# A change to a kernel

A Trainium2 kernel in raw Bass. Each change is traced through the code before it is run; then its result is given, and at the end why.

## The inputs

The reference program's inputs, by name, type and shape:

~~~text
x: float32 [32, 64, 128]
ctx_1024: float32 [32, 1601, 128]
L0_xattn_qkv_w: float32 [384, 128]
L0_xattn_qkv_b: float32 [384]
L0_xattn_sa_out_w: float32 [128, 128]
L0_xattn_sa_out_b: float32 [128]
L0_xattn_in_proj_w: float32 [384, 128]
L0_xattn_in_proj_b: float32 [384]
L0_xattn_mha_out_w: float32 [128, 128]
L0_xattn_mha_out_b: float32 [128]
L0_xattn_lin1_w: float32 [512, 128]
L0_xattn_lin1_b: float32 [512]
L0_xattn_lin2_w: float32 [128, 512]
L0_xattn_lin2_b: float32 [128]
L0_xattn_ln1_g: float32 [128]
L0_xattn_ln1_b: float32 [128]
L0_xattn_ln2_g: float32 [128]
L0_xattn_ln2_b: float32 [128]
L0_xattn_ln3_g: float32 [128]
L0_xattn_ln3_b: float32 [128]
L0_attn_wq: float32 [128, 128]
L0_attn_w_down: float32 [128, 64]
L0_attn_wk_up: float32 [64, 128]
L0_attn_wv_up: float32 [64, 128]
L0_attn_wo: float32 [128, 128]
L0_ffn_gate_weight: float32 [32, 128]
L0_ffn_e_score_correction_bias: float32 [32]
L0_ffn_experts_gate_up: float32 [32, 128, 128]
L0_ffn_experts_down: float32 [32, 128, 64]
L0_ffn_shared_gate_w: float32 [128, 128]
L0_ffn_shared_up_w: float32 [128, 128]
L0_ffn_shared_down_w: float32 [128, 128]
L1_xattn_W_Q: float32 [128, 128]
L1_xattn_b_Q: float32 [128]
L1_xattn_W_K: float32 [128, 128]
L1_xattn_b_K: float32 [128]
L1_xattn_W_V: float32 [128, 128]
L1_xattn_b_V: float32 [128]
L1_xattn_W_O: float32 [128, 128]
L1_xattn_b_O: float32 [128]
L1_attn_Wq: float32 [128, 128]
L1_attn_bq: float32 [128]
L1_attn_Wk: float32 [128, 128]
L1_attn_bk: float32 [128]
L1_attn_Wv: float32 [128, 128]
L1_attn_bv: float32 [128]
L1_attn_Wo: float32 [128, 128]
L1_attn_bo: float32 [128]
L1_attn_Ws1: float32 [128, 64]
L1_attn_bs1: float32 [64]
L1_attn_Ws2: float32 [64, 1]
L1_attn_bs2: float32 [1]
L1_ffn_W_in: float32 [2040, 128]
L1_ffn_b_in: float32 [2040]
L1_ffn_W_out: float32 [128, 2040]
~~~

## The kernel

This version passes the check below. Parts that the changes do not touch are left out, as marked.

~~~python
from contextlib import ExitStack
import numpy as np
import concourse.bass as bass
from concourse import mybir
ALU = mybir.AluOpType
ACT = mybir.ActivationFunctionType
AX = mybir.AxisListType
F32 = mybir.dt.float32
BF16 = mybir.dt.bfloat16
B, S, D, NK = 32, 64, 128, 1601
N = B * S
CH = 512
NC = N // CH
EPS = 1e-5
MASKED = -1e30
E, EI, TOPK, NG, TOPG = 32, 64, 6, 8, 4
GS = E // NG
ROUTE_SCALE = 2.5
TREES, NODES, INNER, LEAVES = 8, 255, 127, 128
FF = 512
SEL_K = 16
RAW = 96
ROWS = 98
TILE = 128
KTILES = [(t * TILE, min(TILE, NK - t * TILE)) for t in range(-(-NK // TILE))]
BIG = 3e38
SLOTS = 4
class Attention:
# ... lines 29 to 75 left out
    def merged(self, main, prep, keys):
        K, V, M, R = ([j for j in self.jobs if j[0] == k] for k in "KVMR")
# ... lines 78 to 80 left out
        n = self.NE
        parts = [[] for _ in range(n)]
        first, steps = FIRST, n - 1 - FIRST
        for i, v in enumerate(V):
            parts[i // 2 if self.H == 16 else i].append(v)
        for i, m in enumerate(M):
            parts[first + i * steps // len(M)].append(m)
        parts[n - 1].append(("Z", 0))
        out = [("S", 0)] if main else []
        for e in range(n):
# ... lines 91 to 94 left out
            if prep:
                out += parts[e]
            if keys and e == n - KSTEP:
                out += K
# ... lines 99 to 105 left out
FIRST, KSTEP = 2, 3
WORK = 3
def bank_plan(att):
    order = [s for s in att.merged(False, True, True) if s[0] in "KVMR"]
    count = [0] * WORK
    plan = {}
    for u in range(2):
        for j, job in enumerate(order):
            bank = (u * len(order) + j) % WORK
            plan[(u, job)] = (bank, count[bank], j)
            count[bank] += 1
    lead = [0] * WORK
    first = []
    for j in range(att.nk):
        bank = plan[(1, ("K", j))][0]
        first.append((bank, lead[bank]))
        lead[bank] += 1
    return plan, count, len(order), lead, first
XA0 = Attention("xa0", 8, True)
SA0 = Attention("sa0", 16, False, masked=True, values_k=64)
XA1 = Attention("xa1", 16, True)
SA1 = Attention("sa1", 16, False, masked=True)
W_PARTS = [("mean", 1), ("centre", D), ("ones", D), ("c_q", D), ("c_k", D), ("c_v", D), ("c_o", D), ("c_wq", D), ("bias", 64),
# ... lines 129 to 140 left out
W_COLS = _o
W_EARLY = W_AT["xa0_v"][0]
B_PARTS = [("ident16", D), ("tree", INNER + LEAVES + 1), ("hm2", 2), ("hm4", 4), ("krow", S), ("qrow", S)]
# ... lines 144 to 147 left out
B_COLS = _o
BIASES = ["c_bq", "c_bk", "c_bv", "c_bo", "g1", "b1", "bq0", "bk0", "bo0", "g2", "b2", "l1b0", "l1b1", "l1b2", "l1b3",
          "l2b", "g3", "b3", "bq1", "bk1", "bo1", "s_bq", "s_bk", "s_bo", "bs1", "bs2", "thr0", "thr1"]
BIAS_AT = {n: i for i, n in enumerate(BIASES)}
assert len(BIASES) <= 64
def kernel_body(nc, xT, ctxT, wpack, bpack, experts, picks, trees, outT):
    ctx = ExitStack()
    with ctx:
        def sb(name, shape, dt):
            return ctx.enter_context(nc.sbuf_tensor(name, shape, dt))
        sems = {}
        def sem(name):
            if name not in sems:
                sems[name] = ctx.enter_context(nc.semaphore(name))
            return sems[name]
        ps = ctx.enter_context(nc.psum_tensor("ps", [128, 8, 512], F32))
        W = sb("W", [128, W_COLS], F32)
        WB = sb("WB", [128, B_COLS], BF16)
        X = sb("X", [128, N], F32)
        T = sb("T", [128, N], F32)
        ABO = sb("ABO", [128, 10240], F32)
        A = ABO[:, 0:N]
        Bt = ABO[:, N:2 * N]
        C = sb("C", [128, N], F32)
        QS = sb("QS", [128, 4, N], BF16)
        HL = sb("HL", [128, 2, N], BF16)
        HLQ = ABO[:, 2 * N:3 * N].bitcast(BF16).rearrange("p (a n) -> p a n", a=2)
        CT = sb("CT", [128, 2, NK], F32)
        KST = sb("KST", [128, 2, 4, NK], BF16)
        KSA = KST[:, :, :, :].rearrange("p a g k -> p (a g k)")[:, 0:4 * N].rearrange("p (g n) -> p g n", g=4)
        KSS = sb("KSS", [128, 2, 4, S], BF16)
        V = sb("V", [128, 2, len(KTILES), 144], F32)
        QW = sb("QW", [128, 2, 16 * S], BF16)
        QSL = sb("QSL", [128, 2, 4, S], BF16)
        Pb = sb("Pb", [128, 2, 1024], F32)
        OE = sb("OE", [128, 2, 320], F32)
        MX = sb("MX", [128, 2, 32], F32)
        MG = sb("MG", [128, 2, 8], F32)
        MH = sb("MH", [128, 2, 8, 2], BF16)
        epst = sb("epst", [128, 1], F32)
        WARM = sb("WARM", [128, 1], F32)
        DEV = sb("DEV", [128, 16], F32)
        COL = sb("COL", [128, 16], F32)
        DEC = sb("DEC", [128, 2, CH], BF16)
        NSB = sb("NSB", [B, 2, S], BF16)
        def w(name, a=0, b=None, rows=128):
            o, n = W_AT[name]
            return W[0:rows, o + a:o + (n if b is None else b)]
        def wb(name, rows=128):
            o, n = B_AT[name]
            return WB[0:rows, o:o + n]
        def bias(name, rows=128):
            o = W_AT["bias"][0] + BIAS_AT[name]
            return W[0:rows, o:o + 1]
        def ck(t, c):
            return t[:, c * CH:(c + 1) * CH]
        def hi_bank(c):
            return ps[:, 4 + c, :]
        def lo_bank(c):
            return ps[:, c, :]
        def spread(role, eng, call, c, ready):
            diag_s, spread_s = sem("diag"), sem("spread")
            n = NC * call + c
            if role == "dve":
                eng.wait_ge(*ready)
                nc.vector.tensor_tensor(ck(C, c).rearrange("p (t q) -> p t q", t=4),
                                        w("ident").unsqueeze(1).broadcast_to([128, 4, 128]),
                                        COL[:, 4 * c:4 * c + 4].unsqueeze(2).broadcast_to([128, 4, 128]), ALU.mult
                                        ).then_inc(diag_s, 1)
            if role == "pe":
                eng.wait_ge(diag_s, n + 1)
                nc.tensor.matmul(hi_bank(c), w("ones"), ck(C, c), start=True, stop=True).then_inc(spread_s, 1)
            return spread_s, NC * call + 1
        def layernorm(role, eng, call, src, dst, ready, gain=None, shift=None):
            mean_s, xc_s, sq_s, var_s, sd_s, rc_s, scaled_s, out_s = (
                sem(f"ln_{k}") for k in ("mean", "centred", "square", "var", "dev", "recip", "scaled", "out"))
            n = call * NC
            rows = call + (call > 0)
            if role == "pe":
                for c in range(NC):
                    if ready is not None:
                        eng.wait_ge(ready[0], ready[1] + c)
                    nc.tensor.matmul(lo_bank(c), w("centre"), ck(src, c), start=True, stop=True).then_inc(mean_s, 1)
                for c in range(NC):
                    eng.wait_ge(sq_s, n + c + 1)
                    for i in range(4):
                        t = 4 * c + i
                        mm = nc.tensor.matmul(hi_bank(c // 2 * 2)[:, t % 8:t % 8 + 1], C[:, t * 128:(t + 1) * 128],
                                              w("mean", 0, 1), start=True, stop=True)
                    if c % 2:
                        mm.then_inc(var_s, 1)
            if role == "dve":
                for c in range(NC):
                    eng.wait_ge(mean_s, n + c + 1)
                    nc.vector.tensor_copy(ck(dst, c), lo_bank(c)).then_inc(xc_s, 1)
            if role == "act":
                nc.scalar.activation(WARM[:, :], epst[:, :], ACT.Sqrt)
                for c in range(NC):
                    eng.wait_ge(xc_s, n + c + 1)
                    nc.scalar.activation(ck(C, c), ck(dst, c), ACT.Square).then_inc(sq_s, 1)
            for h in range(2):
                if role == "act":
                    eng.wait_ge(var_s, 2 * call + h + 1)
                    nc.scalar.activation(DEV[:, 8 * h:8 * h + 8], hi_bank(2 * h)[:, 0:8], ACT.Sqrt, bias=epst[:, 0:1]
                                         ).then_inc(sd_s, 1)
                if role == "dve":
                    eng.wait_ge(sd_s, 2 * call + h + 1)
                    nc.vector.reciprocal(COL[:, 8 * h:8 * h + 8], DEV[:, 8 * h:8 * h + 8]).then_inc(rc_s, 1)
            for c in range(NC):
                spread_s, first = spread(role, eng, rows, c, (rc_s, 2 * call + c // 2 + 1))
            for c in range(NC):
                if role == "dve":
                    eng.wait_ge(xc_s, n + c + 1)
                    eng.wait_ge(spread_s, first + c)
                    if gain is None:
                        nc.vector.tensor_tensor(ck(dst, c), ck(dst, c), hi_bank(c), ALU.mult).then_inc(out_s, 1)
                    else:
                        nc.vector.scalar_tensor_tensor(ck(dst, c), ck(dst, c), bias(gain), hi_bank(c),
                                                       ALU.mult, ALU.mult).then_inc(scaled_s, 1)
                if role == "act" and gain is not None:
                    eng.wait_ge(scaled_s, n - NC + c + 1)
                    nc.scalar.activation(ck(dst, c), ck(dst, c), ACT.Identity, bias=bias(shift)).then_inc(out_s, 1)
            return out_s, n + 1
        def split_rows(role, eng, call, done, stacked, kind):
            stacked_s = sem("stacked")
            if role == "sp":
                eng.wait_ge(done[0], done[1] + NC - 1)
                order, parts = ((0, 0, 1), HLQ) if kind == "q" else ((0, 1, 0), HL)
                for g in range(4):
                    for p, part in enumerate(order):
                        eng.dma_start(stacked[32 * p:32 * p + 32, g, :],
                                      parts[32 * g:32 * g + 32, part, :]).then_inc(stacked_s, 16)
            return stacked_s, (call + 1) * 12 * 16
        def project_split(role, eng, call, weights, bname, ready, parts):
            pe_s, hi_s, lo_s = sem("proj_sum"), sem("proj_hi"), sem("proj_lo")
            n = call * NC
            for c in range(NC):
                if role == "pe":
                    eng.wait_ge(ready[0], ready[1] + c)
                    nc.tensor.matmul(lo_bank(c), weights, ck(T, c), start=True, stop=True).then_inc(pe_s, 1)
                if role == "act":
                    eng.wait_ge(pe_s, n + c + 1)
                    nc.scalar.activation(ck(parts[:, 0, :], c), lo_bank(c), ACT.Identity,
                                         bias=bias(bname)).then_inc(hi_s, 1)
                if role == "dve":
                    eng.wait_ge(hi_s, n + c + 1)
                    nc.vector.scalar_tensor_tensor(ck(parts[:, 1, :], c), lo_bank(c), bias(bname), ck(parts[:, 0, :], c),
                                                   ALU.add, ALU.subtract).then_inc(lo_s, 1)
            return lo_s, n + 1
        def load_context(role, eng, att, item):
            if role == "sp":
                eng.dma_start(CT[:, item, :], ctxT[item]).then_inc(sem(f"cross_ctx{item}"), 16)
        def attention(role, eng, att, part, inputs_ready, src=None, banks_ready=None):
            plan, per_pair, n_jobs, lead, first_keys = bank_plan(att)
            t = att.name
            kind = "cross" if att.cross else "self"
            W_, hg = att.W, att.hg
            Oall = (ABO[:, 6144:6144 + B * att.NO] if att.H == 8 else ABO[:, 0:B * att.NO]).rearrange(
                "p (b o) -> p b o", b=B)
            kst = KST if att.cross else KSS
            s_ctx = [sem(f"{kind}_ctx{i}") for i in range(2)]
            s_q = [sem(f"{kind}_q{i}") for i in range(2)]
            s_kst = [sem(f"{kind}_kst{i}") for i in range(2)]
            s_oout = [sem(f"{kind}_oout{i}") for i in range(2)]
            filled = sem(f"{kind}_filled")
            free = [sem(f"{kind}_free{i}") for i in range(WORK)]
            khi, mx, negm = sem(f"{kind}_khi"), sem(f"{kind}_mx"), sem(f"{kind}_negm")
            qbuilt, scores, exps, pv, oev = (sem(f"{kind}_{k}") for k in ("qbuilt", "scores", "exps", "pv", "oev"))
            ready = sem(f"{kind}_ready")
            kst_dmas = 12 if att.cross else 1
            rows = att.krows if att.masked else RAW
            counted = {}
            if att is SA1 or att is XA1:
                prev = XA0 if att.cross else SA0
                _, prev_pair, prev_jobs, _, _ = bank_plan(prev)
                for name, n in (("filled", prev_jobs), ("khi", prev.nk), ("mx", 2 if prev.cross else 1), ("negm", 1),
                                ("qbuilt", 1), ("scores", prev.NE), ("exps", prev.NE), ("pv", prev.NE), ("oev", 1)):
                    counted[f"{kind}_{name}"] = B * n
                for name, n in (("ctx", 1), ("q", 1), ("kst", kst_dmas), ("oout", 1)):
                    for i in range(2):
                        counted[f"{kind}_{name}{i}"] = B // 2 * 16 * n
                for i in range(WORK):
                    counted[f"{kind}_free{i}"] = B // 2 * prev_pair[i]
                counted[f"{kind}_ready"] = 1
            def base(s):
                return counted.get(s.name, 0)
            def settled(eng, role):
                eng.sem_inc(sem(f"{role}_settled"), 1)
            def half(b):
                if isinstance(b, int):
                    return b % 2, b // 2
                i, k = b
                return k % 2, i + k // 2
            def val(b):
                return b if isinstance(b, int) else b[0] * 2 + b[1]
            def cycle(b, job):
                if job[0] != "K":
                    return b
                return b - 1 if isinstance(b, int) else (b[0], b[1] - 1)
            def at_lead(b, job):
                return job[0] == "K" and isinstance(b, int) and b == 0
            def after_last_keys(b, job):
                return (att.cross and job[0] != "K" and isinstance(b, int) and b == B - 1
                        and plan[(0, job)][2] > plan[(0, ("K", 0))][2])
            def bank_of(b, job):
                if at_lead(b, job):
                    return first_keys[job[1]][0]
                return plan[(half(cycle(b, job))[0], job)][0]
            def filled_at(b, job):
                if at_lead(b, job):
                    return job[1] + 1
                c = cycle(b, job)
                keys = att.nk if after_last_keys(b, job) else 0
                return att.nk + val(c) * n_jobs + plan[(half(c)[0], job)][2] + 1 - keys
            def held_before(b, job):
                if at_lead(b, job):
                    return first_keys[job[1]][1]
                u, pair = half(cycle(b, job))
                bank, before, _ = plan[(u, job)]
                if after_last_keys(b, job):
                    before -= sum(plan[(u, ("K", j))][0] == bank for j in range(att.nk))
                return lead[bank] + pair * per_pair[bank] + before
            def freed_at(b, job):
                return held_before(b, job) + 1
            def is_first(b, n=1):
                return isinstance(b, int) and b < n
# ... lines 374 to 458 left out
            def act_step(main, prep, step):
# ... lines 460 to 478 left out
                if k == "K":
# ... lines 480 to 484 left out
                    eng.wait_ge(filled, base(filled) + filled_at(b, step))
                    nc.scalar.activation(HL[:, 0, c0:c0 + n], ps[:, 5 + bank_of(b, step), 0:n], ACT.Identity,
                                         bias=bias(f"bk{t[-1]}")).then_inc(khi, 1)
                if k == "R" and j == 0:
# ... lines 489 to 493 left out
            def dve_step(main, prep, step):
# ... lines 495 to 500 left out
                if k == "K":
                    c0, n = att.kchunks[j]
                    eng.wait_ge(khi, base(khi) + val(b) * len(att.kchunks) + j + 1)
                    nc.vector.scalar_tensor_tensor(HL[:, 1, c0:c0 + n], pb[:, 0:n], bias(f"bk{t[-1]}"),
                                                   HL[:, 0, c0:c0 + n], ALU.add, ALU.subtract).then_inc(free[bank], 1)
                if k == "V":
                    eng.wait_ge(filled, base(filled) + filled_at(b, step))
# ... lines 508 to 546 left out
            def pool_item(b):
                u, pair = half(b)
                eng.wait_ge(s_q[u], base(s_q[u]) + (pair + 1) * 16)
                if not is_first(b, 2):
                    eng.wait_ge(scores, base(scores) + (val(b) - 1) * att.NE)
                settled(eng, role)
                hm = wb("hm2" if hg == 2 else "hm4", rows=rows)
                out = QW[0:rows, u, 0:W_].rearrange("p (g h q) -> p g h q", g=4, h=hg)
                q4 = QSL[0:rows, u, :, :].unsqueeze(2).broadcast_to([rows, 4, hg, S])
                m4 = hm.unsqueeze(1).unsqueeze(3).broadcast_to([rows, 4, hg, S])
                nc.gpsimd.tensor_tensor(out, q4, m4, ALU.mult).then_inc(qbuilt, 1)
            def sp_context(b):
                u, pair = half(b)
                if not is_first(b, 2):
                    bb = b - 2 if isinstance(b, int) else (b[0] - 1, b[1])
                    last_v = ("V", len(att.vjobs) - 1)
                    eng.wait_ge(filled, base(filled) + filled_at(bb, last_v))
                    settled(eng, role)
                if not att.cross:
                    kk = att.values_k
                    eng.dma_start(CT[0:kk, u, 0:S], src[0:kk, bass.ds(val(b) * S, S)]).then_inc(s_ctx[u], 16)
                elif not is_first(b, 2):
                    eng.dma_start(CT[:, u, :], ctxT[val(b)]).then_inc(s_ctx[u], 16)
            def sp_queries(b):
                u, pair = half(b)
                if not is_first(b, 2):
                    eng.wait_ge(qbuilt, base(qbuilt) + val(b) - 1)
                    settled(eng, role)
                eng.dma_start(QSL[0:rows, u, :, :], QS[0:rows, :, bass.ds(val(b) * S, S)]).then_inc(s_q[u], 16)
            def sp_keys(b):
                u, pair = half(b)
                if not att.cross:
                    if not is_first(b, 2):
                        eng.wait_ge(scores, base(scores) + (val(b) - 1) * att.NE)
                        settled(eng, role)
                    eng.dma_start(KSS[0:rows, u, :, :], KSA[0:rows, :, bass.ds(val(b) * S, S)]).then_inc(s_kst[u], 16)
            def sp_stack(b):
                u, pair = half(b)
                if not is_first(b, 2):
                    eng.wait_ge(scores, base(scores) + (val(b) - 1) * att.NE)
                    settled(eng, role)
                for j in range(max(0, 4 - WORK), 4):
                    eng.wait_ge(free[bank_of(b, ("K", j))], base(free[bank_of(b, ("K", j))]) + freed_at(b, ("K", j)))
                    settled(eng, role)
                for p, part in enumerate((0, 1, 0)):
                    for g in range(4):
                        ins = eng.dma_start(KST[32 * p:32 * p + 32, u, g, :], HL[32 * g:32 * g + 32, part, 0:NK])
                        ins.then_inc(s_kst[u], 16)
            def sp_out(b):
                u, pair = half(b)
                eng.wait_ge(oev, base(oev) + val(b) + 1)
                settled(eng, role)
                eng.dma_start(Oall[:, val(b), :] if isinstance(b, int) else Oall[:, bass.ds(val(b), 1), :],
                              OE[:, u, 0:att.NO] if isinstance(b, int) else OE[:, u, 0:att.NO].unsqueeze(1)
                              ).then_inc(s_oout[u], 16)
            step_of = {"pe": pe_step, "act": act_step, "dve": dve_step}
            if part == "first" and att.cross:
                if role in step_of:
                    for j in range(att.nk):
                        step_of[role](None, 0, ("K", j))
                if role == "sp":
                    sp_stack(0)
                return None
            if part == "first":
                if role == "sp":
                    eng.wait_ge(*inputs_ready)
                    eng.wait_ge(sem("mask_rows"), 16 * (2 if att is SA0 else 2 + 8))
# ... lines 614 to 623 left out
            if role == "pe" and att is not SA1:
                eng.wait_ge(sem("ones_set"), 3)
            if role == "sp" or (role == "pool" and att.cross):
                eng.wait_ge(*inputs_ready)
            if role in step_of:
                f = step_of[role]
                def item(main, prep, keys):
                    for step in att.merged(main is not None, prep is not None, keys is not None):
                        f(main, keys if step[0] == "K" else prep, step)
# ... lines 633 to 640 left out
            if role == "pool":
# ... lines 642 to 644 left out
                with eng.Fori(1, B // 2) as i:
                    pool_item((i, 0))
                    pool_item((i, 1))
            if role == "sp":
                def sp_item(main, ahead):
                    if ahead is not None:
                        sp_context(ahead)
                        sp_queries(ahead)
                        if not is_first(ahead):
                            sp_stack(ahead)
                    if main is not None:
                        sp_out(main)
                def sp_self(main, ahead):
                    if ahead is not None:
                        sp_context(ahead)
                        sp_queries(ahead)
                    if main is not None:
                        sp_out(main)
                    if ahead is not None:
                        sp_keys(ahead)
# ... lines 665 to 688 left out
        def attention_out(role, eng, att, call, wname, den, bname, dst, residual):
# ... lines 690 to 695 left out
            nb = CH // S
            n = call * NC
            more = sum(att.blocks) - 2
            sel_before = NC * sum(sum(a.blocks) - 2 for a in (XA0, SA0, XA1)[:call])
            ms, quad = W_AT["m_sel"][0], W_AT["quad"][0]
            flat = CT[:, :, :].rearrange("p a n -> p (a n)")
            REC = flat[:, 0:CH]
            def own(c):
                return flat[:, (c + 1) * CH:(c + 2) * CH]
            def sel(r, c):
                return ck(C, c) if r == 0 else Pb[:, c // 2, c % 2 * CH:(c % 2 + 1) * CH]
            def bank(r, c):
                return lo_bank(c) if r == 0 else hi_bank(c)
            def block(r, h, c):
                return Oall[:, nb * c:nb * (c + 1), att.bases[r] + h * S:att.bases[r] + (h + 1) * S]
            def by_item(x):
                return x.rearrange("p (b q) -> p b q", b=nb)
            for c in range(NC):
                if role == "act":
                    if c == 0:
                        for s in s_oout:
# ... lines 717 to 741 left out
            if role == "dve":
                eng.wait_ge(den_s, n + NC)
                nc.vector.reciprocal(REC, ps[:, 4, :]).then_inc(rec_s, 1)
            if role == "act":
                eng.wait_ge(rec_s, call + 1)
                for c in range(NC):
                    nc.scalar.activation(own(c), REC, ACT.Copy, scale=W[:, quad + c:quad + c + 1]).then_inc(own_s, 1)
            def spread_heads(c):
                eng.wait_ge(own_s, n + c + 1)
                for r in range(2):
                    nc.tensor.matmul(bank(r, c), w(den, 64 + r * D, 64 + (r + 1) * D), own(c),
                                     start=True, stop=True).then_inc(spread_s, 1)
# ... lines 754 to 779 left out
        def diagonal_attention(role, eng, ready):
# ... lines 781 to 783 left out
            for c in range(NC):
                if role == "pe":
                    eng.wait_ge(ready[0], ready[1] + c)
                    nc.tensor.matmul(lo_bank(c), w("c_q"), ck(T, c), start=True, stop=True).then_inc(s["q"], 1)
                    nc.tensor.matmul(hi_bank(c), w("c_k"), ck(T, c), start=True, stop=True).then_inc(s["k"], 1)
                if role == "act":
                    eng.wait_ge(s["q"], c + 1)
                    nc.scalar.activation(ck(A, c), lo_bank(c), ACT.Identity, bias=bias("c_bq")).then_inc(s["qev"], 1)
# ... lines 792 to 796 left out
            for c in range(NC):
                if role == "pe":
# ... lines 799 to 804 left out
                    if c % 2:
                        mm.then_inc(s["s"], 1)
                if role == "act":
                    eng.wait_ge(s["v"], c + 1)
                    nc.scalar.activation(ck(Bt, c), lo_bank(c), ACT.Identity, bias=bias("c_bv")).then_inc(s["vev"], 1)
            for h in range(2):
                cols = slice(8 * h, 8 * h + 8)
                if role == "dve":
# ... lines 813 to 816 left out
                    nc.vector.scalar_tensor_tensor(COL[:, cols], hi_bank(2 * h)[:, 0:8], root, DEV[:, cols],
                                                   ALU.mult, ALU.subtract).then_inc(s["rel"], 1)
                if role == "act":
                    eng.wait_ge(s["rel"], h + 1)
                    nc.scalar.activation(COL[:, cols], COL[:, cols], ACT.Exp).then_inc(s["e"], 1)
# ... lines 822 to 844 left out
        def dense_ff(role, eng, ready):
            s = {k: sem(f"ff_{k}") for k in ("h", "relu", "y", "out")}
            nf = FF // D
            for f in range(nf + 1):
                for c in range(NC):
                    buf = Bt if f % 2 == 0 else C
                    if f < nf:
                        if role == "pe":
# ... lines 853 to 856 left out
                            nc.tensor.matmul(hi_bank(c), w("lin1", f * D, (f + 1) * D), ck(T, c),
                                             start=True, stop=True).then_inc(s["h"], 1)
                        if role == "act":
                            if f >= 2:
                                eng.wait_ge(s["y"], (f - 2) * NC + c + 1)
# ... lines 862 to 876 left out
        def add_to_stream(role, eng, ready):
            s = sem("l0_added")
            if role == "dve":
                for c in range(NC):
                    eng.wait_ge(ready[0], ready[1] + c)
                    nc.vector.tensor_tensor(ck(X, c), ck(X, c), ck(T, c), ALU.add).then_inc(s, 1)
            return s, 1
        def rotary(role, eng, call, wname, rows, srcT, ready, parts):
            s = {k: sem(f"rot_{k}") for k in ("pe", "cos", "sin", "rot", "hi", "lo")}
            n = call * NC
            o = W_AT["rope"][0]
            nb = CH // S
            for c in range(NC):
# ... lines 890 to 895 left out
                if role == "dve":
                    def tab(k):
                        return W[:, o + k * S:o + (k + 1) * S].unsqueeze(1).broadcast_to([128, nb, S])
                    eng.wait_ge(s["pe"], n + c + 1)
                    if call:
                        eng.wait_ge(s["lo"], c + 1)
                    nc.vector.tensor_tensor(ck(A, c).rearrange("p (b q) -> p b q", b=nb),
# ... lines 903 to 909 left out
                    nc.vector.tensor_tensor(ck(A, c), ck(A, c), ck(Bt, c), ALU.add).then_inc(s["rot"], 1)
                if role == "act":
                    eng.wait_ge(s["rot"], n + c + 1)
                    nc.scalar.activation(ck(parts[:, 0, :], c), ck(A, c), ACT.Copy).then_inc(s["hi"], 1)
                if role == "pool":
                    eng.wait_ge(s["hi"], n + c + 1)
                    nc.gpsimd.tensor_tensor(ck(parts[:, 1, :], c), ck(A, c), ck(parts[:, 0, :], c),
                                            ALU.subtract).then_inc(s["lo"], 1)
            return s["lo"], n + 1
        def moe_stage(role, eng, ready):
            s = {k: sem(f"moe_{k}") for k in ("logit", "score", "chain", "parts", "turned", "weights", "gu", "gate",
                                             "hid", "mid", "down", "out", "xhi", "xlo", "whi", "wlo")}
            NT = N // 128
            at = [0]
            def area(n):
                at[0] += n
                return ABO[:, at[0] - n:at[0]]
            SC = area(NT * E).rearrange("p (t e) -> p t e", t=NT)
            SFC = area(NT * E).rearrange("p (t e) -> p t e", t=NT)
            GSC = area(NT * 12).rearrange("p (t e) -> p t e", t=NT)
            GM8 = area(NT * 8).rearrange("p (t e) -> p t e", t=NT)
            GR = area(NT * 12).rearrange("p (t e) -> p t e", t=NT)
            GM = area(NT * 8).rearrange("p (t e) -> p t e", t=NT)
            MK = area(NT * 34).rearrange("p (t e) -> p t e", t=NT)
            MK8 = area(NT * 8).rearrange("p (t e) -> p t e", t=NT)
            MR = area(NT * 34).rearrange("p (t e) -> p t e", t=NT)
            TW = area(NT * E).rearrange("p (t e) -> p t e", t=NT)
            SM = area(NT)
            CBS = area(NT * E).bitcast(BF16).rearrange("p (t e) -> p t e", t=NT)
            CTT = HL[0:2 * E, 0, :]
            assert at[0] <= 2 * N
            XP = HLQ
            WP = ABO[:, 3 * N:3 * N + SLOTS * 2 * D].bitcast(BF16).rearrange("p (s a n) -> p s a n", s=SLOTS, a=2)
            if role == "pe":
# ... lines 944 to 948 left out
                mm.then_inc(s["logit"], 1)
            if role == "act":
                eng.wait_ge(s["logit"], 1)
                nc.scalar.activation(SC, ps[:, 0, :].rearrange("p (t e) -> p t e", t=NT), ACT.Sigmoid
# ... lines 953 to 961 left out
            if role == "dve":
                n = [0]
                def link(ins, wait=True):
                    n[0] += 1
                    ins.then_inc(s["chain"], 1)
                    if wait:
                        eng.wait_ge(s["chain"], n[0])
# ... lines 969 to 993 left out
                link(nc.vector.tensor_copy(CBS[:, :, 0:E], TW))
                nc.vector.tensor_tensor(CBS[:, :, E:2 * E], TW, CBS[:, :, 0:E], ALU.subtract).then_inc(s["parts"], 1)
            if role == "act":
                eng.wait_ge(s["turned"], 1)
                for i in range(2):
                    nc.scalar.activation(CTT[:, i * 1024:(i + 1) * 1024], ps[0:2 * E, 6 + i, :].bitcast(BF16), ACT.Copy
                                         ).then_inc(s["weights"], 1)
            NI = E // 2 + 1
            loads = [sem(f"moe_load{i}") for i in range(SLOTS)]
            def ew(item_slot, k):
                if item_slot is None:
                    return w("shared", k * D, (k + 1) * D)
                return CT[:, item_slot // 2, (item_slot % 2 * 3 + k) * D:(item_slot % 2 * 3 + k + 1) * D]
            def unit(sweep, item, cc):
                return (item + sweep * NI) * 2 + cc
            def up(sweep, item, slot, cc):
# ... lines 1010 to 1020 left out
                else:
                    if cc == 0:
                        eng.wait_ge(s["wlo"], sweep * (NI - 1) + item)
                    for k in range(2):
                        for i, (a, b) in enumerate(((0, 0), (1, 0), (0, 1))):
                            nc.tensor.matmul(ps[:, 2 + 2 * k + cc, :], WP[:, slot, a, k * D:(k + 1) * D],
                                             ck(XP[:, b, :], 2 * sweep + cc), start=(i == 0), stop=(i == 2))
                    mm = nc.tensor.matmul(ps[:, 6 + cc, :], HL[0:2 * E, 1, slot * 128:(slot + 1) * 128],
                                          ck(CTT, 2 * sweep + cc), start=True, stop=True)
                mm.then_inc(s["gu"], 1)
            def down(sweep, item, slot, cc, last=False):
                if slot is None and sweep:
                    eng.wait_ge(s["out"], cc + 1)
                eng.wait_ge(s["hid"], unit(sweep, item, cc) + 1)
                nc.tensor.matmul(ps[:, cc, :], ew(slot, 2), Pb[:, 1, cc * CH:(cc + 1) * CH],
                                 start=(slot is None), stop=last).then_inc(s["down"], 1)
            def pe_item(sweep, item, slot, prev, prev_slot):
                for cc in range(2):
                    up(sweep, item, slot, cc)
                    down(sweep, prev, prev_slot, cc)
            def raw(slot):
                return CT[:, slot // 2, slot % 2 * 3 * D:(slot % 2 * 3 + 2) * D]
            def act_parts(sweep, item, slot):
                if not isinstance(item, int) or item > SLOTS:
                    eng.wait_ge(s["down"], unit(sweep, item, 0) - 2 * SLOTS + 2)
                elif sweep:
                    eng.wait_ge(s["down"], unit(sweep, item, 0) - 2 * SLOTS)
                eng.wait_ge(loads[slot], (sweep * (NI - 1) * 32 // SLOTS) + ((item - 1 - slot) * (32 // SLOTS)) + 32)
                nc.scalar.activation(WP[:, slot, 0, :], raw(slot), ACT.Copy).then_inc(s["whi"], 1)
            def pool_parts(sweep, item, slot):
                eng.wait_ge(s["whi"], sweep * (NI - 1) + item)
                eng.sem_inc(sem("pool_settled"), 1)
                nc.gpsimd.tensor_tensor(WP[:, slot, 1, :], raw(slot), WP[:, slot, 0, :], ALU.subtract
                                        ).then_inc(s["wlo"], 1)
            def act_item(sweep, item):
                for cc in range(2):
                    eng.wait_ge(s["gu"], unit(sweep, item, cc) + 1)
                    nc.scalar.activation(Pb[:, 0, cc * CH:(cc + 1) * CH], ps[:, 2 + cc, :], ACT.Silu
                                         ).then_inc(s["gate"], 1)
            def dve_item(sweep, item, shared=False):
                for cc in range(2):
                    h = Pb[:, 1, cc * CH:(cc + 1) * CH]
                    eng.wait_ge(s["gate"], unit(sweep, item, cc) + 1)
                    if sweep or not (isinstance(item, int) and item == 0):
                        eng.wait_ge(s["down"], unit(sweep, item, cc) - 1)
                    ins = nc.vector.tensor_tensor(h, ps[:, 4 + cc, :], Pb[:, 0, cc * CH:(cc + 1) * CH], ALU.mult)
                    if not shared:
                        ins.then_inc(s["mid"], 1)
                        eng.wait_ge(s["mid"], unit(sweep, item, cc) + 1 - 2 * (sweep + 1))
                        ins = nc.vector.tensor_tensor(h, h, ps[:, 6 + cc, :], ALU.mult)
                    ins.then_inc(s["hid"], 1)
            def sp_item(sweep, item, slot):
                if not isinstance(item, int):
                    eng.wait_ge(s["down"], unit(sweep, item, 0) - 2 * SLOTS + 2)
                elif sweep:
                    eng.wait_ge(s["down"], unit(sweep, item, 0) - 2 * SLOTS)
                eng.dma_start(CT[:, slot // 2, slot % 2 * 3 * D:(slot % 2 + 1) * 3 * D], experts[item - 1]
                              ).then_inc(loads[slot], 16)
                eng.dma_start(HL[0:2 * E, 1, slot * 128:(slot + 1) * 128], picks[item - 1]).then_inc(loads[slot], 16)
            if role == "sp":
                eng.wait_ge(ready[0], ready[1])
            for sweep in range(2):
                if role == "pe":
                    up(sweep, 0, None, 0)
                    up(sweep, 0, None, 1)
                    if sweep == 0:
                        eng.wait_ge(s["parts"], 1)
                        for t in range(NT):
                            tr = nc.tensor.transpose(ps[0:2 * E, 6 + t // 8, :].bitcast(BF16)[:, t % 8 * 128:(t % 8 + 1) * 128],
# ... lines 1090 to 1097 left out
                    for cc in range(2):
                        down(sweep, NI - 1, SLOTS - 1, cc, last=True)
                if role == "act":
                    act_parts(sweep, 1, 0)
                    act_item(sweep, 0)
# ... lines 1103 to 1117 left out
                if role == "dve":
# ... lines 1119 to 1122 left out
                    for cc in range(2):
                        eng.wait_ge(s["down"], unit(sweep, NI - 1, cc) + 1)
                        x = ck(X, 2 * sweep + cc)
                        nc.vector.tensor_tensor(x, x, ps[:, cc, :], ALU.add).then_inc(s["out"], 1)
                if role == "sp":
                    for k in range(SLOTS):
                        sp_item(sweep, k + 1, k)
# ... lines 1130 to 1133 left out
        def tree_stage(role, eng, ready):
# ... lines 1135 to 1137 left out
            WOFF = (0, INNER, NODES, NODES + D, NODES + 2 * D)
            TCOLS = WOFF[4] + 2
            tree_c = B_AT["tree"][0]
            def tw(slot, k, rows=128, cols=128):
                o = slot % 2 * TCOLS + WOFF[k]
                return CT[0:rows, slot // 2, o:o + cols]
            def unit(sweep, tree, cc):
                return (tree + sweep * TREES) * 2 + cc
            def logits(sweep, tree, slot, cc):
                if cc == 0:
                    eng.wait_ge(loads[slot], loads_before + sweep * 16 * TREES // SLOTS + (tree - slot) * (16 // SLOTS) + 16)
                x = ck(T, 2 * sweep + cc)
                nc.tensor.matmul(ps[0:INNER, 2 + cc, :], tw(slot, 0, cols=INNER), x, start=True, stop=True)
                nc.tensor.matmul(ps[:, 4 + cc, :], tw(slot, 1), x, start=True, stop=True).then_inc(s["log"], 1)
            def paths(sweep, tree, cc):
                eng.wait_ge(s["dec"], unit(sweep, tree, cc) + 1)
                nc.tensor.matmul(ps[0:INNER, 6, :], WB[0:INNER, tree_c:tree_c + INNER], DEC[0:INNER, cc, :],
                                 start=True, stop=True)
                nc.tensor.matmul(ps[:, 7, :], WB[0:INNER, tree_c + INNER:tree_c + NODES], DEC[0:INNER, cc, :],
                                 start=True, stop=True).then_inc(s["path"], 1)
            def down(sweep, tree, slot, cc, first=False, last=False):
                eng.wait_ge(s["msk"], (unit(sweep, tree, cc) + 1) * 2)
                if first and sweep:
                    eng.wait_ge(s["out"], cc + 1)
                nc.tensor.matmul(ps[:, cc, :], tw(slot, 2, rows=INNER), Pb[0:INNER, cc, 0:CH], start=first, stop=False)
                nc.tensor.matmul(ps[:, cc, :], tw(slot, 3), Pb[:, cc, CH:2 * CH], start=False, stop=last
                                 ).then_inc(s["down"], 1)
            def pe_tree(sweep, tree, slot, first=False, last=False):
                logits(sweep, tree, slot, 0)
                if not first:
                    down(sweep, tree - 1, (slot - 1) % SLOTS, 1, first=(isinstance(tree, int) and tree == 1))
                paths(sweep, tree, 0)
                logits(sweep, tree, slot, 1)
                down(sweep, tree, slot, 0, first=(isinstance(tree, int) and tree == 0), last=last)
                paths(sweep, tree, 1)
            def biases(slot, leaf, rows):
                o = slot % 2 * TCOLS + WOFF[4] + leaf
                return CT[0:rows, slot // 2, o:o + 1]
            def act_tree(sweep, tree, slot):
                for cc in range(2):
                    n = unit(sweep, tree, cc)
                    eng.wait_ge(s["log"], n + 1)
                    if sweep or not (isinstance(tree, int) and tree == 0):
                        eng.wait_ge(s["down"], n - 1)
                    nc.scalar.activation(Pb[0:INNER, cc, 0:CH], ps[0:INNER, 2 + cc, :], ACT.Silu,
                                         bias=biases(slot, 0, INNER))
                    nc.scalar.activation(Pb[:, cc, CH:2 * CH], ps[:, 4 + cc, :], ACT.Silu, bias=biases(slot, 1, 128)
                                         ).then_inc(s["acts"], 1)
            def dve_tree(sweep, tree, slot):
                for cc in range(2):
                    n = unit(sweep, tree, cc)
                    eng.wait_ge(s["acts"], n + 1)
                    nc.vector.tensor_scalar(DEC[0:INNER, cc, :], ps[0:INNER, 2 + cc, :], biases(slot, 0, INNER), 0.0,
                                            ALU.add, ALU.is_gt).then_inc(s["dec"], 1)
                    eng.wait_ge(s["path"], n + 1)
                    for k, rows, thr in ((0, INNER, "thr0"), (1, 128, "thr1")):
                        h = Pb[0:rows, cc, k * CH:(k + 1) * CH]
                        nc.vector.scalar_tensor_tensor(h, ps[0:rows, 6 + k, :], bias(thr, rows), h, ALU.is_ge,
                                                       ALU.mult).then_inc(s["msk"], 1)
            def sp_tree(sweep, tree, slot):
                if sweep or tree >= SLOTS:
                    eng.wait_ge(s["down"], unit(sweep, tree, 0) - 2 * SLOTS + 2)
                eng.dma_start(CT[:, slot // 2, slot % 2 * TCOLS:(slot % 2 + 1) * TCOLS], trees[tree]
                              ).then_inc(loads[slot], 16)
            if role == "sp":
                eng.wait_ge(ready[0], ready[1])
            if role == "pe":
                for c in range(NC):
                    eng.wait_ge(ready[0], ready[1] + c)
            for sweep in range(2):
                if role == "pe":
                    for tree in range(TREES):
                        pe_tree(sweep, tree, tree % SLOTS, first=(tree == 0), last=(tree == TREES - 1))
                    down(sweep, TREES - 1, (TREES - 1) % SLOTS, 1, last=True)
                if role == "act":
                    for tree in range(TREES):
                        act_tree(sweep, tree, tree % SLOTS)
                if role == "dve":
                    for tree in range(TREES):
                        dve_tree(sweep, tree, tree % SLOTS)
                    for cc in range(2):
                        eng.wait_ge(s["down"], unit(sweep, TREES - 1, cc) + 1)
                        x = ck(X, 2 * sweep + cc)
                        nc.vector.tensor_tensor(x, x, ps[:, cc, :], ALU.add).then_inc(s["out"], 1)
                if role == "sp":
                    for tree in range(TREES):
                        sp_tree(sweep, tree, tree % SLOTS)
            return s["out"], 1
        def choice_stage(role, eng, ready):
            s = {k: sem(f"ch_{k}") for k in ("h", "relu", "i", "imp", "rows", "chain", "not")}
            if role == "pe":
# ... lines 1229 to 1231 left out
                for c in range(NC):
                    eng.wait_ge(s["relu"], c + 1)
                    nc.tensor.matmul(ps[0:1, 4 + c, :], w("ws2", rows=64), A[0:64, c * CH:(c + 1) * CH],
                                     start=True, stop=True).then_inc(s["i"], 1)
            if role == "act":
                for c in range(NC):
                    eng.wait_ge(s["h"], c + 1)
# ... lines 1239 to 1244 left out
            IM = C[0:B, 0:S]
            TOP = [C[0:B, 64 + 8 * i:72 + 8 * i] for i in range(2)]
            LEFT = [C[0:B, 128 + S * i:128 + S * (i + 1)] for i in range(2)]
            if role == "sp":
                eng.wait_ge(s["imp"], NC)
                eng.dma_start(IM, Bt[0:1, :].rearrange("a (b q) -> a b q", b=B)).then_inc(s["rows"], 16)
                eng.wait_ge(s["not"], 2)
                for k, stacked in enumerate((KSA, QS)):
                    for g in range(4):
                        eng.dma_start(stacked[98:99, g, :].rearrange("a (b q) -> a b q", b=B), NSB[:, k, :]
                                      ).then_inc(sem("mask_rows"), 16)
            if role == "dve":
# ... lines 1257 to 1267 left out
        def program(role, eng):
            first_w, stream, rest_w = sem("loaded_first"), sem("loaded_stream"), sem("loaded_rest")
            if role == "sp":
                eng.dma_start(W[:, 0:W_EARLY], wpack[:, 0:W_EARLY]).then_inc(first_w, 16)
                load_context(role, eng, XA0, 0)
# ... lines 1273 to 1278 left out
            if role == "pool":
# ... lines 1280 to 1282 left out
                nc.gpsimd.memset(QS[96:98, :, :].rearrange("p g n -> p (g n)"), 0.0).then_inc(sem("ones_set"), 1)
            if role == "act":
                eng.wait_ge(sem("eps_set"), 1)
            eng.wait_ge(first_w, 16)
# ... lines 1287 to 1292 left out
            eng.wait_ge(rest_w, 32)
            q_lo = project_split(role, eng, 0, w("c_wq"), "bq0", s, HLQ)
            s = split_rows(role, eng, 0, q_lo, QS, "q")
            attention(role, eng, XA0, "rest", s, None, (q_lo[0], q_lo[1] + NC - 1))
# ... lines 1297 to 1300 left out
            s = add_to_stream(role, eng, s)
            if role == "sp":
                for stacked, row in ((KSA, "krow"), (QS, "qrow")):
                    eng.dma_start(stacked[98:99, :, :].rearrange("a g (b q) -> a (g b) q", b=B),
                                  wb(row, rows=1).unsqueeze(1).broadcast_to([1, 4 * B, S])).then_inc(sem("mask_rows"), 16)
            s = layernorm(role, eng, 4, X, T, s)
            q_lo = rotary(role, eng, 0, "sa0_q", D, T, s, HLQ)
            s = split_rows(role, eng, 1, q_lo, QS, "q")
            lat_pe, lat = sem("lat_pe"), sem("lat_out")
            if role == "pe":
                for c in range(NC):
                    eng.wait_ge(q_lo[0], q_lo[1] + c)
                    nc.tensor.matmul(lo_bank(c)[0:64, :], w("down"), ck(T, c), start=True, stop=True).then_inc(lat_pe, 1)
            if role == "act":
                for c in range(NC):
                    eng.wait_ge(lat_pe, c + 1)
                    nc.scalar.activation(C[0:64, c * CH:(c + 1) * CH], lo_bank(c)[0:64, :], ACT.Copy).then_inc(lat, 1)
            k_lo = rotary(role, eng, 1, "sa0_k", 64, C, (lat, 1), HL)
            if role == "sp":
                eng.wait_ge(lat, NC)
            attention(role, eng, SA0, "first", s, C)
# ... lines 1322 to 1326 left out
            if role == "pe":
                eng.wait_ge(s[0], NC)
            if role == "sp":
                eng.wait_ge(s[0], NC)
            load_context(role, eng, XA1, 0)
            load_context(role, eng, XA1, 1)
            attention(role, eng, XA1, "first", None)
            s = layernorm(role, eng, 6, X, T, s)
            q_lo = project_split(role, eng, 1, w("xa1_q"), "bq1", s, HLQ)
            s = split_rows(role, eng, 3, q_lo, QS, "q")
            attention(role, eng, XA1, "rest", s, None, (q_lo[0], q_lo[1] + NC - 1))
            s = attention_out(role, eng, XA1, 2, "xa1_o", "den16", "bo1", X, X)
            s = layernorm(role, eng, 7, X, T, s)
            s = choice_stage(role, eng, s)
            q_lo = project_split(role, eng, 2, w("sa1_q"), "s_bq", s, HLQ)
            s = split_rows(role, eng, 4, q_lo, QS, "q")
            if role == "pe":
                eng.wait_ge(q_lo[0], q_lo[1] + NC - 1)
            k_lo = project_split(role, eng, 3, w("sa1_k"), "s_bk", (sem("ln_out"), 7 * NC + 1), HL)
            s = split_rows(role, eng, 5, k_lo, KSA, "k")
            attention(role, eng, SA1, "first", s, T)
# ... lines 1348 to 1354 left out
        def _(eng):
            program("pe", eng)
        @block.vector
        def _(eng):
            program("dve", eng)
        @block.scalar
        def _(eng):
            program("act", eng)
        @block.gpsimd
        def _(eng):
            program("pool", eng)
        @block.sync
        def _(eng):
            res, s = program("sp", eng)
            stored = sem("stored")
            eng.wait_ge(s[0], s[1] + NC - 1)
            eng.dma_start(outT, res[:, :]).then_inc(stored, 16)
            eng.wait_ge(stored, 16)
def _values(att, wv, bv):
    wa = np.zeros((wv.shape[0], att.NV), wv.dtype)
    ba = np.zeros((128, att.NV), wv.dtype)
    for r, quad, h0, nh, v0, oc in att.groups:
        for i in range(nh):
            a, h = v0 + i * (att.d + 1), h0 + i
            wa[:, a:a + att.d] = wv[:, h * att.d:(h + 1) * att.d]
            if bv is not None:
                ba[:, a:a + att.d] = bv[h * att.d:(h + 1) * att.d][None, :]
            ba[:, a + att.d] = 1.0
    return wa, ba
def _outputs(att, wo):
    out = np.zeros((128, 2, D), wo.dtype)
    for r, quad, h0, nh, v0, oc in att.groups:
        for i in range(nh):
            a = 32 * quad + i * (att.d + 1)
            out[a:a + att.d, r] = wo[(h0 + i) * att.d:(h0 + i + 1) * att.d]
    return out.reshape(128, 2 * D)
def _denominators(att):
    pick = np.zeros((128, 2, 32), np.float32)
    spread = np.zeros((4, 32, 2, D), np.float32)
    for r, quad, h0, nh, v0, oc in att.groups:
        for i in range(nh):
            a = 32 * quad + i * (att.d + 1)
            pick[a + att.d, r, h0 + i] = 1.0
            if h0 + i == 0:
                pick[a + att.d, r, att.H:] = 1.0
            spread[:, h0 + i, r, a:a + att.d] = 1.0
    return np.concatenate([pick.reshape(128, 64), spread.reshape(128, 2 * D)], axis=1)
def _tree_paths():
    path = np.zeros((128, NODES + 1), np.float32)
    need = np.zeros(NODES, np.float32)
    for n in range(NODES):
        k = n
        while k > 0:
            parent, right = (k - 1) // 2, (k - 1) % 2
            path[parent, n] = 1.0 if right else -1.0
            need[n] += right
            k = parent
    return path, need - 0.5
def kernel(**inputs):
# ... lines 1414 to 1421 left out
    def put(name, a):
        o, n = W_AT[name]
        a = np.asarray(a)
        assert a.shape[1] == n, (name, a.shape, n)
        wp[:a.shape[0], o:o + n] = a
    bs = np.zeros((128, 64), z)
    def put_bias(name, a):
        bs[:len(a), BIAS_AT[name]] = a
# ... lines 1430 to 1531 left out
    def put16(name, a):
        o, n = B_AT[name]
        bp[:a.shape[0], o:o + n] = a
# ... lines 1535 to 1545 left out
    for name, a in (("xT", xT), ("ctxT", ctxT), ("wpack", wp), ("bpack", bp), ("experts", experts), ("picks", picks),
# ... lines 1547 to 1549 left out
        args.append(nc.dram_tensor(name, a.shape, mybir.dt.from_np(a.dtype), kind="ExternalInput").ap())
    args.append(nc.dram_tensor("outT", (D, N), F32, kind="ExternalOutput").ap())
# ... lines 1552 to 1555 left out
~~~

## The check

Each version is built for the chip and then run in the instruction-level simulator with its race detector on. The run must end, and the outputs must be finite and agree with the reference within bounds. A version can fail by a data race, a semaphore race, a deadlock, NaN or inf, wrong values, a read of memory that it has not written, or a refusal by the build. The simulator fills memory that was never written with NaN and refuses most reads of bytes that still belong to an earlier tile. The race detector takes semaphore waits and drains, with what follows from them, as order. Queue order serves between TensorE's matmuls and transposes, except in the row-tile case below; on another engine it does not order a compute instruction's write after an earlier compute instruction's read, whatever the distance. It also counts as data races, when nothing orders them, two engines on one PSUM bank and 32-partition quadrant, reads included; two matmuls from different row tiles of one tiling mode into one bank and quadrant; and two Pool instructions in which different Q7 cores both read or both write the same 16 partitions, the cores being counted from each operand's start partition. A wait on an engine's compute instruction covers its earlier compute instructions. Most reads of SBUF or PSUM bytes last written under another tensor's name are refused, padding included.

## Change 1, to the kernel above

~~~diff
--- before.py
+++ after.py
@@ -269,15 +269,15 @@
                     nc.scalar.activation(ck(dst, c), ck(dst, c), ACT.Identity, bias=bias(shift)).then_inc(out_s, 1)
             return out_s, n + 1
         def split_rows(role, eng, call, done, stacked, kind):
-            stacked_s = sem("stacked")
-            if role == "sp":
+            stacked_s = sem(f"stacked{call}")
+            order, parts = ((0, 0, 1), HLQ) if kind == "q" else ((0, 1, 0), HL)
+            if role in ("sp", "act"):
                 eng.wait_ge(done[0], done[1] + NC - 1)
-                order, parts = ((0, 0, 1), HLQ) if kind == "q" else ((0, 1, 0), HL)
-                for g in range(4):
+                for g in ((0, 1) if role == "sp" else (2, 3)):
                     for p, part in enumerate(order):
                         eng.dma_start(stacked[32 * p:32 * p + 32, g, :],
                                       parts[32 * g:32 * g + 32, part, :]).then_inc(stacked_s, 16)
-            return stacked_s, (call + 1) * 12 * 16
+            return stacked_s, 12 * 16
         def project_split(role, eng, call, weights, bname, ready, parts):
             pe_s, hi_s, lo_s = sem("proj_sum"), sem("proj_hi"), sem("proj_lo")
             n = call * NC
~~~

### Trace

1. The diff has one hunk, in `split_rows`.
   - The semaphore changes from the shared `stacked` to `stacked{call}`.
   - `order, parts` moves out of the role test.
   - ACT joins SP in waiting on `done` and issuing DMAs: SP takes g = 0, 1 and ACT takes g = 2, 3, with three DMAs per g.
   - The returned threshold changes from `(call + 1) * 12 * 16` to `12 * 16`.
   - Buffers touched: HLQ or HL (read), QS or KSA (written).

2. Count per call. SP issues 2 × 3 = 6 DMAs (96) and ACT issues 6 (96). `stacked{call}` therefore ends at 192 = `12 * 16`. A waiter at 192 needs every increment, so the order of the two queues cannot satisfy it early. The count closes.

3. Is ACT legal as an issuer? The Trainium skill page on DMA describes DMAs from ACT as HWDGE, used for plain copies. These are bf16 to bf16, SBUF to SBUF, with 32 partitions from dim 0. Legal.

4. Does ACT's wait hang? In call 0 ACT waits for `proj_lo` ≥ 4. DVE raises it after `hi_s`, which ACT has already issued in `project_split`. In call 1 Pool raises `rot_lo` after `s["hi"]`, also issued earlier by ACT. At call 5, `project_split` call 3 returns n + 1 = 13, so the wait is for 16; all four ACT evictions precede it. No cycle appears.

5. Are ACT's source bytes ready? Part 0 is ACT's own write and part 1 is DVE's or Pool's. The lo instruction waits for hi, so the wait on the last lo covers both. Closed by `eng.wait_ge(done[0], done[1] + NC - 1)`.

6. Could ACT's write to QS overtake an older reader? In call 3, QS was last read by `sp_queries` of SA0. Its completion on `s_q` feeds the Pool build, then scores, PV, `oev` and `oout`. `attention_out` has ACT loop over `s_oout`, though its remaining lines are partly left out. The projection that call 3 waits for lies downstream of that stage. No fault shows there.

7. Semaphore number: six names replace one. The printed names amount to fewer than the 256 on the core, of which some are reserved, so five more raise no shown limit.

8. Who waits for each new semaphore? The returned pair is the only printed handle.
   - Call 0: `s` goes to XA0 "rest", where SP does `eng.wait_ge(*inputs_ready)`.
   - Call 1: `s` goes to SA0 "first", where SP waits on it.
   - Call 2 is in left-out lines of `program`.
   - Call 3: `s` goes to XA1 "rest".
   - Call 4: `s = split_rows(role, eng, 4, q_lo, QS, "q")`.
   - Call 5: `s = split_rows(role, eng, 5, k_lo, KSA, "k")`, then `attention(role, eng, SA1, "first", s, T)`.

9. Is call 4's pair used between those lines? The printed lines between are PE's wait on `q_lo` and `project_split` call 3, whose `ready` is `(sem("ln_out"), 7 * NC + 1)`. Neither uses `s`, and call 5 rebinds it. Before the change, call 5's threshold was 6 × 192 = 1152 on one semaphore, reachable only once call 4's 192 had also arrived. Now the waiter needs `stacked5` ≥ 192, to which call 4 contributes nothing.

10. Does something else order call 4? SA1's SP waits in "first" are `stacked5` and `mask_rows` ≥ 16 × 10. The mask rows are separate DMAs into row 98. `q_lo` marks HLQ being written, not copied. Call 5's DMAs wait for `proj_lo` ≥ 16, raised by DVE after ACT and PE work; that chain involves no completion of call 4's DMAs. Is queue order enough? The Trainium skill's DMA page says completion is not FIFO per issuing engine, and that a DMA reading bytes an earlier one writes must wait on its semaphore. It does not close this.

11. The conflict: call 4 writes `stacked[32 * p:32 * p + 32, g, :]` of QS, from both queues. `sp_queries` in SA1 reads `QS[0:rows, :, bass.ds(val(b) * S, S)]` with all four g, and for items 0 and 1 `is_first(b, 2)` skips even the `qbuilt` wait. A write and a read of the same QS bytes are left unordered.

12. A second effect: call 4's DMAs read HLQ, which is ABO columns 4096 to 6143. SA1's `Oall` is `ABO[:, 0:B * att.NO]`, written by `sp_out`. If NO is 320, the OE row width, it spans 10240 columns and covers HLQ. Its reads also lack a completion wait. Call 5 copies from HL and is covered by its own semaphore.

13. Weighing: counts, legality and progress hold. The lost wait on `stacked4` leaves QS unordered on every schedule unless unseen lines wait on that name, while `s` no longer carries it. Finite output may still result, so the forecast is a data race on QS between the call 4 stacking DMAs and SA1's query DMAs.

Verdict before the run: it fails with a data race (chance of passing: 8 in 100).

### Result

The version passed the check. It also gave the right result on a Trainium2 chip.

## Why change 1 passed

A near version failed with a semaphore race:

~~~text
SemaphoreRace: Activation (I-8941) increments semaphore 152:stacked from 400 to 416 and is not ordered after SP (I-10631)'s wait for it >= 384, which can be met by SP (I-10623) (incremented it to 208), Activation (I-8918) (incremented it to 224), SP (I-10624) (incremented it to 240), Activation (I-8919) (incremented it to 256), SP (I-10625) (incremented it to 272), Activation (I-8920) (incremented it to 288), SP (I-10626) (incremented it to 304), Activation (I-8921) (incremented it to 320), SP (I-10627) (incremented it to 336), Activation (I-8922) (incremented it to 352), SP (I-10628) (incremented it to 368), Activation (I-8923) (incremented it to 384) and also by Activation (I-8918) (increm [cut]
~~~

From that version to this one:

~~~diff
--- before.py
+++ after.py
@@ -270,5 +270,5 @@
             return out_s, n + 1
         def split_rows(role, eng, call, done, stacked, kind):
-            stacked_s = sem("stacked")
+            stacked_s = sem(f"stacked{call}")
             order, parts = ((0, 0, 1), HLQ) if kind == "q" else ((0, 1, 0), HL)
             if role in ("sp", "act"):
@@ -278,5 +278,5 @@
                         eng.dma_start(stacked[32 * p:32 * p + 32, g, :],
                                       parts[32 * g:32 * g + 32, part, :]).then_inc(stacked_s, 16)
-            return stacked_s, (call + 1) * 12 * 16
+            return stacked_s, 12 * 16
         def project_split(role, eng, call, weights, bname, ready, parts):
             pe_s, hi_s, lo_s = sem("proj_sum"), sem("proj_hi"), sem("proj_lo")
~~~

No printed line makes ACT wait on `stacked`, so it can run ahead of SP into the next call. In the near version SP's wait for 384 is call 1's: `(call + 1) * 12 * 16`. As one way to meet that wait, the message lists the 12 increments to 208 through 384. The increment it objects to is ACT's step from 400 to 416, which is likely call 2's since call 1 ends at 384. ACT's early increment could stand in for an unfinished one of call 1. `sem(f"stacked{call}")` with threshold `12 * 16` gives each wait only its own 6 + 6 increments, all needed. The kernel before the change had SP both increment and wait, so SP issued call 2's DMAs only after its wait for call 1's.

The other weak place is call 4, whose pair is overwritten before SA1. The wait on `stacked5` needs the last DMAs of both issuers, and in this kernel that covers their call 4 DMAs. The Trainium skill's DMA page supports this here: each increment is a strongly ordered write, landing after every earlier write from that SDMA engine, and these 32-partition copies use k = 16, so both calls use all 16 engines. Call 4's QS writes are therefore covered. The simulator and the chip run both passed.

The trace in hindsight. Step 10 went wrong. It asked whether queue order suffices and answered with "completion is not FIFO per issuing engine". The page's example of that is a later k = 1 DMA after a k = 16 one. Here `stacked[32 * p:32 * p + 32, g, :]` and its source both have 32 partitions, so k is 16 in both calls, and the order comes from a completed semaphore wait, not from the queue alone. The page's statement that each increment lands after every earlier write from that SDMA engine was not applied. SP and ACT each issue call 4 before call 5, and 192 on `stacked5` needs all of both.

Steps 11 and 12 fall with it: the QS writes and HLQ reads of call 4 are finished before SA1's `sp_queries` and `sp_out`. The passing version has neither fault. Step 13's "on every schedule" is false too. Step 2 counted correctly within a call but never asked whether ACT's next call could add to an open wait, the hazard that the new names remove.

To carry over. When DMAs on one semaphore are split over two issuers, check whether the issuer that does not wait can increment it for the next call with that increment ordered neither after the wait nor after the increments that the wait counts. When an earlier call's wait is dropped, check whether a later full wait includes DMAs from each same issuer over all the same SDMA engines.
